# A change to a kernel

A Trainium2 kernel in raw Bass. Each change is traced through the code before it is run; then its result is given, and at the end why.

## The inputs

From the reference program:

~~~python
kernel_name = 'mk_seq_preln_d1_jaxref_r8_72e79f'
~~~

The reference program's inputs, by name, type and shape:

~~~text
L0_attn_x: float32 [2, 1024, 128]
L0_attn_W_attn: float32 [128, 384]
L0_attn_b_attn: float32 [384]
L0_attn_W_proj: float32 [128, 128]
L0_attn_b_proj: float32 [128]
L0_ffn_Wg: float32 [8, 128]
L0_ffn_W1: float32 [8, 512, 128]
L0_ffn_b1: float32 [8, 512]
L0_ffn_Wo: float32 [128, 256]
L0_ffn_bo: float32 [128]
~~~

## The kernel

This version passes the check below. Parts that the changes do not touch are left out, as marked.

~~~python
import concourse.bass as bass
from concourse import mybir
from contextlib import ExitStack
F32 = mybir.dt.float32
F32R = mybir.dt.float32r
BF16 = mybir.dt.bfloat16
U32 = mybir.dt.uint32
ALU = mybir.AluOpType
ACT = mybir.ActivationFunctionType
AX = mybir.AxisListType
P = 128
B, T, C = 2, 1024, 128
H, DH = 16, 8
WIN, POOLED, LEVELS = 64, 8, 4
NB = T // WIN
GH = 4
NG = H // GH
UNITS = B * NG
LK = LEVELS * POOLED
TT = T // P
SLOTS = 3
SR = SLOTS * GH * DH
E, HID = 8, 256
TOPK = 2
LN_EPS, GATE_EPS = 1e-5, 1e-9
QSCALE = 1.0 / float(DH) ** 0.5
MASKED = -1.0e30
PAD = WIN
C_IDENT = 0
C_BAND = C_IDENT + P
C_PADMASK = C_BAND + WIN
C_POOLW = C_PADMASK + NB * LK
C_DEN = C_POOLW + 1
# ... lines 34 to 41 stand in the diff
    c = np.zeros((P, C_COLS), np.float32)
# ... lines 43 to 50 left out
    for j in range(GH):
        c[j * LK:(j + 1) * LK, C_DEN + j * DH:C_DEN + (j + 1) * DH] = weight[:LK, None]
# ... lines 53 to 59 stand in the diff
    return c
GENERAL = {"bias", "xT", "qk", "kp", "v", "pv", "guard", "shiftT", "proj", "w1", "w2", "x2T", "gatelog", "hidT", "y"}
ACT_LAST = {"v", "hidT"}
# ... lines 63 to 123 stand in the diff
GEN = [s for s in SCHEDULE if s[0] in GENERAL]
# ... lines 125 to 127 left out
HID_BANKS = 5
# ... lines 129 to 134 stand in the diff
        def sb(name, shape, dt=F32):
            return ctx.enter_context(nc.sbuf_tensor(name, shape, dt))
        def sem(name):
            return ctx.enter_context(nc.semaphore(name))
        const = sb("const", [P, C_COLS])
# ... lines 140 to 146 stand in the diff
        bv_lo = sb("bv_lo", [2, C])
# ... lines 148 to 160 stand in the diff
        bproj_b = sb("bproj_b", [P, C])
        bo_b = sb("bo_b", [P, C])
        xT_hi = sb("xT_hi", [P, PAD + T], F32R)
        xT_lo = sb("xT_lo", [P, PAD + T], F32R)
        pool_sum = [sb(f"pool_sum{l}", [P, T // (POOLED << l)]) for l in range(LEVELS)]
        xpool = sb("xpool", [P, NB, LEVELS, POOLED])
        xpool_hi = sb("xpool_hi", [P, NB, LK], F32R)
        xpool_lo = sb("xpool_lo", [P, NB, LK], F32R)
        arena = sb("arena", [P, 4, T], F32R)
        q_hi, q_lo, k_hi, k_lo = (arena[:, n, :] for n in range(4))
        kpool = sb("kpool", [P, NB * LK])
        kpool_hi = sb("kpool_hi", [P, NB * LK], F32R)
        kpool_lo = sb("kpool_lo", [P, NB * LK], F32R)
        vwin = sb("vwin", [P, NB, C])
        vpool = sb("vpool", [P, NB, NG, WIN])
        qst = [sb(f"qst{i}", [P, T], F32R) for i in range(2)]
        qmk = [sb(f"qmk{i}", [P, GH, T], F32R) for i in range(2)]
        kst = [sb(f"kst{i}", [P, PAD + T], F32R) for i in range(2)]
        pks = sb("pks", [SR, NB * LK], F32R)
        pkm = [sb(f"pkm{i}", [P, NB, GH, LK], F32R) for i in range(2)]
# ... lines 181 to 189 left out
        mv = sb("mv", [P, TT, 2])
# ... lines 191 to 197 stand in the diff
        wo_raw = sb("wo_raw", [P, HID])
# ... lines 199 to 203 left out
        x2T = [(xT_hi, xT_lo), (kst[0], kst[1])]
# ... lines 205 to 218 left out
        yout = [sb(f"yout{i}", [P, C]) for i in range(2)]
# ... lines 220 to 229 stand in the diff
        gen_hi = sem("gen_hi")
        gen_dve = sem("gen_dve")
        gen_act = sem("gen_act")
        veps_ready, rstd_ready, xn_ready, ln2_ready = sem("veps_ready"), sem("rstd_ready"), sem("xn_ready"), sem("ln2_ready")
        xb_ready = sem("xb_ready")
        pool_ready, shift_ready = sem("pool_ready"), sem("shift_ready")
# ... lines 236 to 241 left out
        score_full, exp_done, out_done, norm_done, vaug_ready = (sem(n) for n in ("score_full", "exp_done", "out_done", "norm_done", "vaug_ready"))
        w1_fixed = sem("w1_fixed")
# ... lines 244 to 247 left out
        def wait_gen_done(eng, step):
            kind = step[0] in ACT_LAST
            n = sum((s[0] in ACT_LAST) == kind for s in GEN[:GEN_AT[step] + 1])
            eng.wait_ge(gen_act if kind else gen_dve, n)
        def wait_gen_full(eng, step):
            eng.wait_ge(gen_full, GEN_AT[step] + 1)
# ... lines 254 to 260 left out
        @block.sync
# ... lines 262 to 270 stand in the diff
            sp.dma_start(wo_raw[:, :], wo_d).then_inc(late_in, 16)
# ... lines 272 to 282 stand in the diff
                    sp.wait_ge(score_full, (u - 2) * SPU + 2)
                for n, src in enumerate((q_hi, q_hi, q_lo)):
# ... lines 285 to 290 stand in the diff
                for j in range(GH):
                    move(pkm[s][j:SR:GH, :, j, :], pks[j:SR:GH, :].rearrange("p (c k) -> p c k", k=LK)).then_inc(pkm_in[s], 16)
            def load_local(u):
                g, s = u % NG, u % 2
                rows = slice(g * GH * DH, (g + 1) * GH * DH)
                if u >= 2:
                    sp.wait_ge(score_full, (u - 1) * SPU)
                for n, src in enumerate((k_hi, k_lo, k_hi)):
                    move(kst[s][n * 32:(n + 1) * 32, PAD:], src[rows, :]).then_inc(kst_in[s], 16)
                wait_unit_loads(sp, u, QST)
                for j in range(GH):
                    move(qmk[s][j:SR:GH, j, :], qst[s][j:SR:GH, :]).then_inc(qmk_in[s], 16)
            def load_shift(u):
                s = u % 2
                wait_gen_done(sp, ("shiftT", u))
                for n, src in enumerate((nshift_hi, nshift_lo)):
                    move(qmk[s][SR + n:SR + n + 1, :, :].rearrange("p j (i q) -> p (j i) q", q=P), src[:, :])\
# ... lines 308 to 328 stand in the diff
            for i in range(2):
                sp.wait_ge(out_sent[i], 16 * B * TT // 2)
        @block.gpsimd
        def _(gp):
            steps = [0]
            def then(ins):
                steps[0] += 1
                ins.then_inc(pool_step, 1)
                gp.wait_ge(pool_step, steps[0])
            then(gp.memset(nhalf[:, :], -0.5))
            def rstd_of(n, cols):
# ... lines 340 to 346 stand in the diff
            def values_of(hu):
# ... lines 348 to 354 stand in the diff
                half = NB // 2
                for j in range(GH):
# ... lines 357 to 391 stand in the diff
            for step in SCHEDULE:
                if step[0] == "norm":
# ... lines 394 to 412 stand in the diff
                    gp.wait_ge(hid_done, t * E + e + 1)
                    if e > 1:
                        gp.wait_ge(acc_done, adds)
                    adds += 1
                    gp.tensor_tensor(gacc[t % 2][:, :], gacc[t % 2][:, :], gtmp[(adds - 1) % TMP_RING][:, :], ALU.add).then_inc(acc_done, 1)
        @block.scalar
        def _(act):
# ... lines 420 to 424 left out
            for step in SCHEDULE:
                kind = step[0]
                if kind == "xT":
# ... lines 428 to 434 stand in the diff
                    wait_gen_full(act, step)
                    if b:
                        wait_unit_loads(act, NG - 1, QST, KST)
                        wait_unit_loads(act, NG - 2, QST, KST)
                    act.activation(arena[:, 2 * t, 512 * n:512 * (n + 1)], gen_bank(step)[:, :], ACT.Identity,
                                   bias=bias_col[:, t:t + 1]).then_inc(gen_hi, 1)
                elif kind == "v":
                    _, b, n = step
# ... lines 443 to 450 stand in the diff
                    act.activation(w1T_hi[:, n, :], gen_bank(step)[:, :], ACT.Copy).then_inc(gen_hi, 1)
                elif kind == "x2T":
                    _, b, n = step
                    wait_gen_full(act, step)
                    act.activation(x2T[b][0][:, PAD + 512 * n:PAD + 512 * (n + 1)], gen_bank(step)[:, :], ACT.Copy).then_inc(gen_hi, 1)
                elif kind == "score":
# ... lines 457 to 463 left out
                    else:
                        if lo >= P_RING:
                            act.wait_ge(out_done, lo - P_RING + 1)
                        act.activation(prob[lo % P_RING][:, :, :, :],
# ... lines 468 to 473 stand in the diff
                elif kind == "hidden":
                    act.wait_ge(hid_full, hn + 1)
                    if hn == 0:
                        act.wait_ge(out_done, 8 * UNITS)
# ... lines 478 to 489 left out
        def _(dve):
            steps = [0]
            def then(ins):
# ... lines 493 to 547 stand in the diff
                if kind in GENERAL and kind not in ACT_LAST:
                    bk = gen_bank(step)
                    (wait_gen_hi if kind in ACT_FIRST else wait_gen_full)(dve, step)
# ... lines 551 to 567 stand in the diff
                        pair = pool_sum[l - 1][:, :].rearrange("p (a two) -> p a two", two=2)
                        then(dve.tensor_tensor(pool_sum[l][:, :], pair[:, :, 0], pair[:, :, 1], ALU.add))
# ... lines 570 to 579 stand in the diff
                                      xpool_hi[:, :, :].bitcast(F32), ALU.subtract).then_inc(pool_ready, 1)
                elif kind == "qk":
                    _, b, t, n = step
                    cols = slice(512 * n, 512 * (n + 1))
                    dve.scalar_tensor_tensor(arena[:, 2 * t + 1, cols], bk[:, :], bias_col[:, t:t + 1],
                                             arena[:, 2 * t, cols].bitcast(F32), ALU.add, ALU.subtract).then_inc(gen_dve, 1)
                elif kind == "kp":
                    b = step[1]
                    if b:
                        dve.wait_ge(pks_in, 48 * NG)
                    then(dve.scalar_tensor_tensor(kpool[:, :], bk[:, :], bias_col[:, 1:2], const[:, C_PADMASK:C_PADMASK + NB * LK],
                                                  ALU.add, ALU.mult))
# ... lines 592 to 605 stand in the diff
                    if u and m == 0:
# ... lines 607 to 621 left out
                elif kind == "shiftT":
                    u = step[1]
                    if u:
# ... lines 625 to 641 stand in the diff
                    dve.wait_ge(xb_ready, b + 1)
                    dve.tensor_tensor(xres[:, tiles, :], xres[:, tiles, :], bk[:, :].rearrange("p (t c) -> p t c", t=4), ALU.add)\
                       .then_inc(gen_dve, 1)
# ... lines 645 to 651 stand in the diff
                    dve.tensor_copy(woT[:, :, :], bk[:, 0:HID].rearrange("p (a c) -> p a c", a=2))
                    then(dve.tensor_copy(wgT[:, :], bk[:, HID:HID + E]))
                    then(dve.tensor_copy(wgT_hi[:, :], wgT[:, :]))
                    dve.tensor_tensor(wgT_lo[:, :], wgT[:, :], wgT_hi[:, :].bitcast(F32), ALU.subtract).then_inc(gen_dve, 1)
# ... lines 656 to 710 left out
        def _(pe):
            def split3(out, lhs, rhs, start=True, stop=True):
                pe.matmul(out, lhs[0], rhs[0], start=start, stop=False)
# ... lines 714 to 720 stand in the diff
                if kind in GENERAL:
                    bk = gen_bank(step)
                    n = GEN_AT[step]
# ... lines 724 to 740 stand in the diff
                    pe.wait_ge(pool_ready, step[1] + 1)
# ... lines 742 to 763 stand in the diff
                    for i in range(2):
# ... lines 765 to 767 left out
                elif kind == "shiftT":
                    pe.wait_ge(shift_ready, step[1] + 1)
# ... lines 770 to 776 stand in the diff
                        ins = pe.matmul(bk[:, i * C:(i + 1) * C], attT[:, t * P:(t + 1) * P], wproj[:, :], start=True, stop=True)
                elif kind == "w1":
                    pe.wait_ge(w1_fixed, step[1] + 1)
                    if step[1] == 0:
# ... lines 781 to 789 stand in the diff
                elif kind == "x2T":
                    _, b, n = step
                    pe.wait_ge(ln2_ready, 2 * b + n + 1)
# ... lines 793 to 834 left out
                elif kind == "out":
# ... lines 836 to 839 left out
                    if k % 4 == 0:
                        pe.wait_ge(vaug_ready, hu + 1)
# ... lines 842 to 848 stand in the diff
                        for j in range(GH):
                            pe.matmul(o, vaug[hu % 2][:, c % 8, j, :], prob[lo % P_RING][:, i, j, :], start=(j == 0), stop=False)
                        ins = pe.matmul(o, vpool[:, c, u % NG, :], probp[u % 2][:, c, :], start=False, stop=True)
                    ins.then_inc(out_done, 1)
# ... lines 853 to 873 left out
def kernel(**inputs):
# ... lines 875 to 879 left out
    for name in _INS:
        a = np.ascontiguousarray(inputs[name])
        arrays[name] = a
        args.append(nc.dram_tensor(name, a.shape, mybir.dt.from_np(a.dtype), kind="ExternalInput").ap())
    arrays["shape_constants"] = shape_constants(np)
    args.append(nc.dram_tensor("shape_constants", (P, C_COLS), F32, kind="ExternalInput").ap())
    args.append(nc.dram_tensor("out", (B, T, C), F32, kind="ExternalOutput").ap())
# ... lines 887 to 889 left out
~~~

## The check

Each version is built for the chip and then run in the instruction-level simulator with its race detector on. The run must end, and the outputs must be finite and agree with the reference within bounds. A version can fail by a data race, a semaphore race, a deadlock, NaN or inf, wrong values, a read of memory that it has not written, or a refusal by the build. The simulator fills memory that was never written with NaN and refuses most reads of bytes that still belong to an earlier tile.

## Change 1, to the kernel above

~~~diff
--- before.py
+++ after.py
@@ -34,8 +34,7 @@
 C_IOTA = C_DEN + GH * DH
 C_NONPAD = C_IOTA + E
 C_ONES = C_NONPAD + NB * LK
-C_FIRST = C_ONES + P
-C_SEL = C_FIRST + P
+C_SEL = C_ONES + P
 C_HEAD = C_SEL + 2
 C_COLS = C_HEAD + GH
 def shape_constants(np):
@@ -53,7 +52,6 @@
     c[:, C_IOTA:C_IOTA + E] = np.arange(E)
     c[0:2, C_NONPAD:C_NONPAD + NB * LK] = real
     c[0:2, C_ONES:C_ONES + P] = 1.0
-    c[0:2, C_FIRST + WIN:C_FIRST + P] = 1.0
     c[0, C_SEL], c[1, C_SEL + 1] = 1.0, 1.0
     for r in range(2 * GH):
         c[SR + r, C_HEAD + r % GH] = 1.0
@@ -63,61 +61,65 @@
 ACT_FIRST = {"xT", "qk", "w1", "x2T"}
 SPU = 2 + NB // 2
 def schedule():
-    s = [("bias",), ("ln1", 0), ("xT", 0, 0), ("xT", 0, 1), ("pool", 0)]
-    s += [("qk", 0, t, n) for t in range(2) for n in range(2)] + [("kp", 0), ("ln1", 1)]
-    s += [("v", 0, n) for n in range(4)] + [("pv", 0, n) for n in range(4)]
+    s = [("stat", 0, 0), ("weights",), ("apply", 0, 0), ("stat", 0, 1), ("xT", 0, 0), ("apply", 0, 1), ("bias",), ("xT", 0, 1)]
+    s += [("qk", 0, t, n) for t in range(2) for n in range(2)] + [("pool", 0), ("constants",), ("kp", 0)]
+    s += [("v", 0, 0), ("v", 0, 1), ("pv", 0)]
     s += [("guard", 0, m) for m in range(4)] + [("shift", 0), ("shiftT", 0)]
-    local = []
+    local, norms = [], []
+    def attend():
+        u, k = local.pop(0)
+        s.append(("out", u, k))
+        if k % 4 == 1 and norms:
+            s.append(norms.pop(0))
+        if k % 4 == 3:
+            norms.append(("norm", u, k // 4))
     for u in range(UNITS):
-        last_b0 = u == NG - 1
-        prep1 = [("xT", 1, 0), ("xT", 1, 1), ("pool", 1)] + [("qk", 1, t, n) for t in range(2) for n in range(2)] + [("kp", 1)]
+        last_b0, last = u == NG - 1, u == UNITS - 1
         for i in range(SPU):
             s.append(("score", u, i))
             if i >= 2:
                 local.append((u, i - 2))
             if len(local) > 2:
-                s.append(("out",) + local.pop(0))
-                if s[-1][2] % 4 == 3:
-                    s.append(("norm", s[-1][1], s[-1][2] // 4))
+                attend()
+            if u == 0:
+                s += {0: [("stat", 1, 0)], 1: [("apply", 1, 0)], 2: [("stat", 1, 1)], 3: [("apply", 1, 1)]}.get(i, [])
             if last_b0:
-                if i < 5:
-                    s += {0: prep1[0:2], 1: prep1[2:4], 2: prep1[4:5], 3: prep1[5:7], 4: prep1[7:8]}[i]
-            elif u + 1 < UNITS:
-                if 1 <= i <= 4:
-                    s.append(("guard", u + 1, i - 1))
-                if i == 4:
+                s += {0: [("xT", 1, 0), ("xT", 1, 1)], 1: [("qk", 1, 0, 0), ("qk", 1, 0, 1)], 2: [("qk", 1, 1, 0)],
+                      3: [("qk", 1, 1, 1), ("pool", 1)], 4: [("kp", 1)], 8: [("v", 1, 0)], 9: [("v", 1, 1)]}.get(i, [])
+            elif not last:
+                first = 4 if u == 0 else 1
+                if first <= i < first + 4:
+                    s.append(("guard", u + 1, i - first))
+                if i == first + 3:
                     s.append(("shift", u + 1))
-                if i == 6:
+                if i == first + 5:
                     s.append(("shiftT", u + 1))
-            if u == NG and i == 5:
-                s += [("ln2", 0, 0), ("ln2", 0, 1)]
-            if u == NG and i in (7, 8):
-                s.append(("x2T", 0, i - 7))
-            if u == UNITS - 2 and i == 8:
+            if u == NG:
+                s += {5: [("ln2", 0, 0)], 6: [("ln2", 0, 1)], 7: [("x2T", 0, 0)], 8: [("x2T", 0, 1)]}.get(i, [])
+            if u == NG + 1 and i == 8:
                 s.append(("w2",))
-            if u == UNITS - 1:
-                s += {1: [("gatelog", 0)], 2: [("gate", 0)]}.get(i, [])
-                if i >= 2:
-                    s.append(("w1", i - 2))
-        if last_b0 or u == UNITS - 1:
+            if u == NG + 2:
+                s += {7: [("gatelog", 0)], 8: [("gate", 0)]}.get(i, [])
+            if last and i >= 1:
+                s += [("w1", i - 1)] if i < E else [("w1", E - 1)] if i == E else []
+        if last_b0 or last:
             while local:
-                s.append(("out",) + local.pop(0))
-                if s[-1][2] % 4 == 3:
-                    s.append(("norm", s[-1][1], s[-1][2] // 4))
+                attend()
+            s += norms
+            norms.clear()
+            s += [("div", u // NG, 0), ("div", u // NG, 1)]
         if last_b0:
-            s += [("guard", u + 1, m) for m in range(4)] + [("shift", u + 1)]
-            s += [("v", 1, n) for n in range(4)] + [("shiftT", u + 1)] + [("pv", 1, n) for n in range(4)]
-            s += [("proj", 0, 0), ("proj", 0, 1)]
-    s += [("proj", 1, 0), ("proj", 1, 1)]
-    extra = {(0, 0): [("ln2", 1, 0)], (0, 2): [("ln2", 1, 1)], (1, 4): [("x2T", 1, 0)], (1, 6): [("x2T", 1, 1)],
-             (2, 1): [("gatelog", 1)], (2, 3): [("gate", 1)]}
+            s += [("guard", u + 1, m) for m in range(4)] + [("shift", u + 1), ("pv", 1)]
+            s += [("shiftT", u + 1), ("proj", 0, 0), ("proj", 0, 1)]
+    extra = {(0, 4): [("proj", 1, 0)], (0, 5): [("proj", 1, 1)], (1, 0): [("ln2", 1, 0)], (1, 2): [("ln2", 1, 1)],
+             (1, 5): [("x2T", 1, 0)], (2, 0): [("x2T", 1, 1)], (2, 2): [("gatelog", 1)], (2, 4): [("gate", 1)]}
     for t in range(B * TT):
         for e in range(E):
             s.append(("hidden", t, e))
             s += extra.get((t, e), [])
-            if t and e == 2:
+            if t and e == 3:
                 s.append(("hidT", t - 1))
-            if t and e == 4:
+            if t and e == 5:
                 s.append(("y", t - 1))
     return s + [("hidT", B * TT - 1), ("y", B * TT - 1)]
 SCHEDULE = schedule()
@@ -129,6 +131,7 @@
 P_RING = 4
 SIG_RING = 3
 TMP_RING = 4
+STAGES = 4
 def build(nc, x_d, wattn_d, battn_d, wproj_d, bproj_d, wg_d, w1_d, b1_d, wo_d, bo_d, const_d, out_d):
     ctx = ExitStack()
     with ctx:
@@ -140,7 +143,7 @@
         ident = const[:, C_IDENT:C_IDENT + P]
         ident_bf = sb("ident_bf", [P, P], BF16)
         band_bf = sb("band_bf", [P, WIN], BF16)
-        rows2 = sb("rows2", [2, NB * LK + 2 * P], F32R)
+        rows2 = sb("rows2", [2, NB * LK + P], F32R)
         bv2 = sb("bv2", [2, C], F32R)
         bv_raw = sb("bv_raw", [2, C])
         bv_hi = sb("bv_hi", [2, C], F32R)
@@ -148,13 +151,13 @@
         xres = sb("xres", [P, B * TT, C])
         xnorm = sb("xnorm", [P, B * TT, C])
         attT = sb("attT", [P, T])
-        rden = sb("rden", [P, 4 * P])
+        denom = sb("denom", [P, T])
         wattn = attT[:, 0:3 * C]
         wqkv = attT[:, 3 * C:6 * C]
         wqkv_hi = sb("wqkv_hi", [P, 3 * C], F32R)
         wqkv_lo = sb("wqkv_lo", [P, 3 * C], F32R)
-        bias_row = rden[0:1, 0:3 * C]
-        b1_rows = rden[0:4 * E, 3 * C:4 * C]
+        bias_row = denom[0:1, 0:3 * C]
+        b1_rows = denom[0:4 * E, 3 * C:4 * C]
         bias_perm = attT[0:1, 6 * C:8 * C]
         bias_col = sb("bias_col", [P, 2])
         wproj = sb("wproj", [P, C])
@@ -191,7 +194,8 @@
         veps = sb("veps", [P, TT])
         rstd = sb("rstd", [P, TT])
         nhalf = sb("nhalf", [P, TT])
-        w1_stage = [xpool[:, :, :, :].rearrange("p (t a) l k -> p t (a l k)", t=4), kpool[:, :].rearrange("p (t c) -> p t c", t=4)]
+        w1_stage = [xpool[:, :, :, :].rearrange("p (t a) l k -> p t (a l k)", t=4), kpool[:, :].rearrange("p (t c) -> p t c", t=4),
+                    xnorm[:, 0:4, :], xnorm[:, 4:8, :]]
         b1_col = sb("b1_col", [P, 4 * E])
         w1T_hi = qmk[0][:, :, :].rearrange("p a (b n) -> p (a b) n", b=2)
         w1T_lo = arena[:, :, :].rearrange("p a (b n) -> p (a b) n", b=2)
@@ -220,10 +224,12 @@
         bank = [ctx.enter_context(nc.psum_tensor(f"bank{i}", [P, 512], F32)) for i in range(8)]
         def gen_bank(step):
             return bank[5 + GEN_AT[step] % GEN_BANKS]
-        x_in = [sem(f"x_in{b}") for b in range(B)]
+        x_in = [sem(f"x_in{b}") for b in range(3)]
         const_in, wattn_in, late_in = sem("const_in"), sem("wattn_in"), sem("late_in")
-        w1_in = [sem(f"w1_in{i}") for i in range(2)]
+        w1_in = [sem(f"w1_in{i}") for i in range(STAGES)]
         cst_ready = sem("cst_ready")
+        xt_ready = sem("xt_ready")
+        div_done = sem("div_done")
         zero_ready = sem("zero_ready")
         wqkv_ready = sem("wqkv_ready")
         gen_full = sem("gen_full")
@@ -262,9 +268,9 @@
         def _(sp):
             xv = x_d.rearrange("b (t p) c -> b p t c", p=P)
             sp.dma_start(xres[:, 0:TT // 2, :], xv[0, :, 0:TT // 2, :]).then_inc(x_in[0], 16)
-            sp.dma_start(xres[:, TT // 2:TT, :], xv[0, :, TT // 2:TT, :]).then_inc(x_in[0], 16)
             sp.dma_start(const[:, :], const_d).then_inc(const_in, 16)
-            sp.dma_start(xres[:, TT:2 * TT, :], xv[1]).then_inc(x_in[1], 16)
+            sp.dma_start(xres[:, TT // 2:TT, :], xv[0, :, TT // 2:TT, :]).then_inc(x_in[1], 16)
+            sp.dma_start(xres[:, TT:2 * TT, :], xv[1]).then_inc(x_in[2], 16)
             sp.dma_start(wproj[:, :], wproj_d).then_inc(late_in, 16)
             sp.dma_start(bproj_b[:, :], bproj_d.partition_broadcast(P)).then_inc(late_in, 16)
             sp.dma_start(bo_b[:, :], bo_d.partition_broadcast(P)).then_inc(late_in, 16)
@@ -272,11 +278,12 @@
             sp.dma_start(wg_raw[:, :], wg_d).then_inc(late_in, 16)
             def move(dst, src):
                 return sp.dma_start(dst.bitcast(F32), src.bitcast(F32))
+            def load_w1(n):
+                sp.dma_start(w1_stage[n % STAGES], w1_d[n].rearrange("(t p) c -> p t c", p=P)).then_inc(w1_in[n % STAGES], 16)
             def load_stacks(u):
                 b, g, s = u // NG, u % NG, u % 2
                 rows = slice(g * GH * DH, (g + 1) * GH * DH)
-                wait_gen_done(sp, ("qk", b, 1, 1))
-                wait_gen_done(sp, ("kp", b))
+                wait_gen_done(sp, ("qk", b, 0, 1))
                 if u < 2:
                     sp.wait_ge(zero_ready, 1 + u)
                 else:
@@ -285,6 +292,7 @@
                     move(qst[s][n * 32:(n + 1) * 32, :], src[rows, :]).then_inc(qst_in[s], 16)
                 if u:
                     wait_unit_loads(sp, u - 1, PKM)
+                wait_gen_done(sp, ("kp", b))
                 for n, src in enumerate((kpool_hi, kpool_lo, kpool_hi)):
                     move(pks[n * 32:(n + 1) * 32, :], src[rows, :]).then_inc(pks_in, 16)
                 sp.wait_ge(pks_in, 48 * (u + 1))
@@ -308,21 +316,27 @@
                       .then_inc(shift_in[s], 16)
                     move(qst[s][SR + n * GH:SR + (n + 1) * GH, :].rearrange("p (i q) -> p i q", q=P), src[:, :])\
                       .then_inc(shift_in[s], 16)
-            load_stacks(0)
             for u in range(UNITS):
-                load_local(u)
-                if u + 1 < UNITS and u + 1 != NG:
-                    load_stacks(u + 1)
-                load_shift(u)
-                if u + 1 == NG:
-                    load_stacks(u + 1)
+                if u % NG == 0:
+                    load_stacks(u)
+                    load_local(u)
+                if (u + 1) % NG:
+                    if u:
+                        load_stacks(u + 1)
+                    load_shift(u)
+                    if u == 0:
+                        load_stacks(u + 1)
+                    load_local(u + 1)
+                else:
+                    load_shift(u)
                 if u == NG:
-                    wait_gen_full(sp, ("pv", 1, 3))
-                    for i in range(2):
-                        sp.dma_start(w1_stage[i], w1_d[i].rearrange("(t p) c -> p t c", p=P)).then_inc(w1_in[i], 16)
-            for n in range(2, E):
-                wait_gen_done(sp, ("w1", n - 2))
-                sp.dma_start(w1_stage[n % 2], w1_d[n].rearrange("(t p) c -> p t c", p=P)).then_inc(w1_in[n % 2], 16)
+                    wait_gen_full(sp, ("pv", 1))
+                    wait_gen_full(sp, ("x2T", 0, 1))
+                    for i in range(STAGES):
+                        load_w1(i)
+            for n in range(STAGES, E):
+                wait_gen_done(sp, ("w1", n - STAGES))
+                load_w1(n)
             for t in range(B * TT):
                 wait_gen_done(sp, ("y", t))
                 sp.dma_start(out_d[t // TT, (t % TT) * P:(t % TT + 1) * P, :], yout[t % 2][:, :]).then_inc(out_sent[t % 2], 16)
@@ -340,7 +354,7 @@
                 gp.wait_ge(veps_ready, n)
                 gp.tensor_tensor(rstd[:, cols], veps[:, cols], nhalf[:, cols], ALU.pow).then_inc(rstd_ready, 1)
             def add_bproj(b):
-                gp.wait_ge(xn_ready, b + 1)
+                gp.wait_ge(xn_ready, 2 * (b + 1))
                 gp.wait_ge(late_in, 80)
                 gp.tensor_tensor(xres[:, b * TT:(b + 1) * TT, :], xres[:, b * TT:(b + 1) * TT, :],
                                  bproj_b[:, :].unsqueeze(1).broadcast_to([P, TT, C]), ALU.add).then_inc(xb_ready, 1)
@@ -348,7 +362,7 @@
                 u, h = hu // 2, hu % 2
                 b, g = u // NG, u % NG
                 if hu == 0 or hu == UNITS:
-                    for n in range(4):
+                    for n in range(2):
                         wait_gen_done(gp, ("v", b, n))
                 if hu >= 2:
                     gp.wait_ge(out_done, 4 * (hu - 1))
@@ -357,35 +371,38 @@
                     c0 = (g * GH + j) * DH
                     ins = gp.tensor_copy(vaug[hu % 2][:, :, j, j * DH:(j + 1) * DH], vwin[:, h * half:(h + 1) * half, c0:c0 + DH])
                 ins.then_inc(vaug_ready, 1)
-            for i in range(2):
-                gp.memset(kst[i][:, :].bitcast(F32), 0.0)
-                gp.memset(pkm[i][:, :, :, :].bitcast(F32), 0.0)
-                then(gp.memset(qmk[i][:, :, :].bitcast(F32), 0.0))
-                if i == 0:
-                    gp.wait_ge(const_in, 16)
+            def blank_keys(i):
+                then(gp.memset(pkm[i][:, :, :, :].bitcast(F32), 0.0))
+                then(gp.memset(kst[i][:, 0:PAD].bitcast(F32), 0.0))
                 then(gp.memset(kst[i][SR:SR + 2, :].bitcast(F32), 1.0))
                 for j in range(GH):
-                    ins = gp.tensor_copy(pkm[i][SR:SR + 2 * GH, :, j, :],
-                                         const[SR:SR + 2 * GH, C_HEAD + j:C_HEAD + j + 1].unsqueeze(2).broadcast_to([2 * GH, NB, LK]))
-                ins.then_inc(zero_ready, 1)
+                    then(gp.tensor_copy(pkm[i][SR:SR + 2 * GH, :, j, :],
+                                        const[SR:SR + 2 * GH, C_HEAD + j:C_HEAD + j + 1].unsqueeze(2).broadcast_to([2 * GH, NB, LK])))
+            def blank_queries(i):
+                gp.memset(qmk[i][:, :, :].bitcast(F32), 0.0).then_inc(zero_ready, 1)
                 gp.wait_ge(zero_ready, i + 1)
-                if i == 0:
-                    rstd_of(1, slice(0, TT))
-            rstd_of(2, slice(0, TT))
+            gp.wait_ge(const_in, 16)
+            blank_keys(0)
+            rstd_of(1, slice(0, TT // 2))
+            rstd_of(2, slice(0, TT // 2))
+            blank_queries(0)
+            then(gp.memset(vwin[0:WIN, 0, :], 0.0))
             for i in range(2):
                 then(gp.memset(vaug[i][:, :, :, :], 0.0))
                 for j in range(GH):
                     ins = gp.memset(vaug[i][:, :, j, 32 + j * DH:32 + (j + 1) * DH], 1.0)
                 then(ins)
+                if i == 0:
+                    blank_keys(1)
+                    blank_queries(1)
             add_bproj(0)
-            add_bproj(1)
             values_of(0)
             values_of(1)
-            n_ln2 = 0
+            n_ln = 2
             def fix_w1(n):
-                st = w1_stage[n % 2]
+                st = w1_stage[n % STAGES]
                 wait_gen_done(gp, ("bias",))
-                gp.wait_ge(w1_in[n % 2], 16 * (n // 2 + 1))
+                gp.wait_ge(w1_in[n % STAGES], 16 * (n // STAGES + 1))
                 then(gp.tensor_tensor(st[:, :, 0:C - 1], st[:, :, 0:C - 1], st[:, :, C - 1:C].broadcast_to([P, 4, C - 1]), ALU.subtract))
                 gp.tensor_copy(st[:, :, C - 1:C], b1_col[:, 4 * n:4 * n + 4].unsqueeze(2)).then_inc(w1_fixed, 1)
             adds = 0
@@ -394,19 +411,26 @@
                     hu = 2 * step[1] + step[2]
                     if hu + 2 < 2 * UNITS and hu + 2 != UNITS and hu + 2 != UNITS + 1:
                         values_of(hu + 2)
-                elif step == ("v", 1, 3):
+                elif step == ("apply", 1, 1):
+                    n_ln += 1
+                    rstd_of(n_ln, slice(0, TT // 2))
+                    add_bproj(1)
+                elif step == ("apply", 1, 0):
+                    n_ln += 1
+                    rstd_of(n_ln, slice(0, TT // 2))
+                elif step == ("v", 1, 1):
                     values_of(UNITS)
                     values_of(UNITS + 1)
                 elif step[0] == "ln2":
-                    n_ln2 += 1
-                    rstd_of(2 + n_ln2, slice(0, TT // 2))
+                    n_ln += 1
+                    rstd_of(n_ln, slice(0, TT // 2))
                 elif step[0] == "w2":
                     gp.wait_ge(late_in, 80)
                     then(gp.tensor_tensor(wg_raw[:, 0:C - 1], wg_raw[:, 0:C - 1], wg_raw[:, C - 1:C].broadcast_to([E, C - 1]), ALU.subtract))
                     then(gp.memset(wg_raw[:, C - 1:C], 0.0))
-                    fix_w1(0)
-                    fix_w1(1)
-                elif step[0] == "w1" and step[1] >= 2:
+                    for n in range(STAGES):
+                        fix_w1(n)
+                elif step[0] == "w1" and step[1] >= STAGES:
                     fix_w1(step[1])
                 elif step[0] == "hidden" and step[2] > 0:
                     _, t, e = step
@@ -428,7 +452,7 @@
                     _, b, n = step
                     wait_gen_full(act, step)
                     if b:
-                        wait_gen_full(act, ("pv", 0, 3))
+                        wait_gen_full(act, ("pv", 0))
                     act.activation(xT_hi[:, PAD + 512 * n:PAD + 512 * (n + 1)], gen_bank(step)[:, :], ACT.Copy).then_inc(gen_hi, 1)
                 elif kind == "qk":
                     _, b, t, n = step
@@ -443,8 +467,11 @@
                     wait_gen_full(act, step)
                     if b:
                         act.wait_ge(vaug_ready, UNITS)
-                    act.activation(vwin[:, 4 * n:4 * n + 4, :], gen_bank(step)[:, :].rearrange("p (w c) -> p w c", w=4), ACT.Copy)\
-                       .then_inc(gen_act, 1)
+                    full = gen_bank(step)[:, :].rearrange("p (w c) -> p w c", w=4)
+                    act.activation(vwin[:, 8 * n + 1:8 * n + 8:2, :], full, ACT.Copy)
+                    act.activation(vwin[WIN:P, 8 * n:8 * n + 7:2, :], full[0:WIN], ACT.Copy)
+                    k = 4 if n == 0 else 3
+                    act.activation(vwin[0:WIN, 8 * n + 2:8 * n + 2 * k + 1:2, :], full[WIN:P, 0:k, :], ACT.Copy).then_inc(gen_act, 1)
                 elif kind == "w1":
                     n = step[1]
                     wait_gen_full(act, step)
@@ -468,6 +495,14 @@
                                        bank[sc % SCORE_BANKS][:, :].rearrange("p (c j q) -> p c j q", c=2, j=GH), ACT.Exp).then_inc(exp_done, 1)
                         lo += 1
                     sc += 1
+                elif kind == "norm":
+                    _, u, h = step
+                    hu, rows, cols = 2 * u + h, slice(32 * (u % NG), 32 * (u % NG + 1)), slice(512 * h, 512 * (h + 1))
+                    act.wait_ge(out_done, 4 * (hu + 1))
+                    if u == NG and h == 0:
+                        wait_gen_full(act, ("proj", 0, 1))
+                    act.activation(attT[rows, cols], bank[3 + hu % 2][0:32, :], ACT.Copy)
+                    act.activation(denom[rows, cols], bank[3 + hu % 2][32:64, :], ACT.Copy).then_inc(norm_done, 1)
                 elif kind == "gate":
                     act.wait_ge(gsub_ready, step[1] + 1)
                     act.activation(gexp[:, :, :], gexp[:, :, :], ACT.Exp).then_inc(gexp_ready, 1)
@@ -493,55 +528,53 @@
                 steps[0] += 1
                 ins.then_inc(dve_step, 1)
                 dve.wait_ge(dve_step, steps[0])
-            def layer_norm(tiles, sem_out, last_one):
-                k = len(tiles)
+            def statistics(tiles):
                 if lns[0]:
-                    dve.wait_ge(xn_ready, min(lns[0], B))
-                if lns[0] > B:
-                    dve.wait_ge(ln2_ready, lns[0] - B)
+                    dve.wait_ge(xn_ready, min(lns[0], 2 * B))
+                if lns[0] > 2 * B:
+                    dve.wait_ge(ln2_ready, lns[0] - 2 * B)
                 for i, t in enumerate(tiles):
                     ins = dve.bn_stats(stats[:, i, :], xres[:, t, :])
                 then(ins)
-                for i in range(k):
+                for i in range(len(tiles)):
                     ins = dve.bn_aggr(mv[:, i, :], stats[:, i, :])
                 then(ins)
-                dve.tensor_scalar(veps[:, 0:k], mv[:, 0:k, 1], LN_EPS, None, ALU.add).then_inc(veps_ready, 1)
+                dve.tensor_scalar(veps[:, 0:len(tiles)], mv[:, 0:len(tiles), 1], LN_EPS, None, ALU.add).then_inc(veps_ready, 1)
                 lns[0] += 1
+            def normalise(tiles):
                 dve.wait_ge(rstd_ready, lns[0])
                 for i, t in enumerate(tiles):
                     ins = dve.tensor_scalar(xnorm[:, t, :], xres[:, t, :], mv[:, i, 0:1], rstd[:, i:i + 1], ALU.subtract, ALU.mult)
-                if last_one:
-                    then(ins)
-                    ins = dve.memset(xnorm[:, tiles[0]:tiles[-1] + 1, C - 1:C], 1.0)
-                ins.then_inc(sem_out, 1)
+                return ins
+            def tiles_of(b, n):
+                return range(b * TT + 4 * n, b * TT + 4 * n + 4)
             lns = [0]
-            dve.memset(xT_hi[:, 0:PAD].bitcast(F32), 0.0)
-            dve.memset(xT_lo[:, 0:PAD].bitcast(F32), 0.0)
-            then(dve.memset(xpool[:, :, :, :], 0.0))
-            dve.wait_ge(wattn_in, 64)
             def by_d(ap):
                 return ap.rearrange("p (g j d) -> p g d j", g=NG, j=GH)
             def by_row(ap):
                 return ap.rearrange("p (g d j) -> p g d j", g=NG, j=GH)
-            dve.tensor_scalar(by_row(bias_perm[:, 0:C]), by_d(bias_row[:, 0:C]), QSCALE, None, ALU.mult)
-            dve.tensor_copy(by_row(bias_perm[:, C:2 * C]), by_d(bias_row[:, C:2 * C]))
-            dve.tensor_scalar(by_row(wqkv[:, 0:C]), by_d(wattn[:, 0:C]), QSCALE, None, ALU.mult)
-            dve.tensor_copy(by_row(wqkv[:, C:2 * C]), by_d(wattn[:, C:2 * C]))
-            then(dve.tensor_copy(wqkv[:, 2 * C:3 * C], wattn[:, 2 * C:3 * C]))
-            then(dve.tensor_copy(wqkv_hi[:, :], wqkv[:, :]))
-            dve.tensor_tensor(wqkv_lo[:, :], wqkv[:, :], wqkv_hi[:, :].bitcast(F32), ALU.subtract)
-            dve.wait_ge(const_in, 16)
-            dve.tensor_copy(ident_bf[:, :], ident)
-            dve.tensor_copy(band_bf[:, :], const[:, C_BAND:C_BAND + WIN])
-            dve.tensor_copy(rows2[:, :], const[0:2, C_NONPAD:C_NONPAD + NB * LK + 2 * P])
-            dve.tensor_copy(vpool[:, :, :, 32:64].rearrange("p c g d -> p (c g) d"),
-                            const[:, C_DEN:C_DEN + 32].unsqueeze(1).broadcast_to([P, NB * NG, 32]))
-            dve.memset(vpool[:, :, :, 0:32].rearrange("p c g d -> p (c g) d"), 0.0)
-            then(dve.tensor_copy(bv_hi[:, :], bv_raw[:, :]))
-            then(dve.tensor_tensor(bv_lo[:, :], bv_raw[:, :], bv_hi[:, :].bitcast(F32), ALU.subtract))
-            then(dve.tensor_scalar(bv_lo[:, :], bv_lo[:, :], const[0:2, C_SEL + 1:C_SEL + 2], None, ALU.mult))
-            dve.scalar_tensor_tensor(bv2[:, :], bv_hi[:, :].bitcast(F32), const[0:2, C_SEL:C_SEL + 1], bv_lo[:, :], ALU.mult, ALU.add)\
-               .then_inc(wqkv_ready, 1)
+            def weights():
+                dve.memset(xT_hi[:, 0:PAD].bitcast(F32), 0.0)
+                dve.memset(xT_lo[:, 0:PAD].bitcast(F32), 0.0)
+                dve.wait_ge(wattn_in, 64)
+                dve.tensor_scalar(by_row(bias_perm[:, 0:C]), by_d(bias_row[:, 0:C]), QSCALE, None, ALU.mult)
+                dve.tensor_copy(by_row(bias_perm[:, C:2 * C]), by_d(bias_row[:, C:2 * C]))
+                dve.tensor_scalar(by_row(wqkv[:, 0:C]), by_d(wattn[:, 0:C]), QSCALE, None, ALU.mult)
+                dve.tensor_copy(by_row(wqkv[:, C:2 * C]), by_d(wattn[:, C:2 * C]))
+                then(dve.tensor_copy(wqkv[:, 2 * C:3 * C], wattn[:, 2 * C:3 * C]))
+                then(dve.tensor_copy(wqkv_hi[:, :], wqkv[:, :]))
+                dve.tensor_tensor(wqkv_lo[:, :], wqkv[:, :], wqkv_hi[:, :].bitcast(F32), ALU.subtract).then_inc(wqkv_ready, 1)
+            def constants():
+                dve.wait_ge(const_in, 16)
+                dve.tensor_copy(ident_bf[:, :], ident)
+                dve.tensor_copy(band_bf[:, :], const[:, C_BAND:C_BAND + WIN])
+                dve.tensor_copy(rows2[:, :], const[0:2, C_NONPAD:C_NONPAD + NB * LK + P])
+                then(dve.tensor_copy(bv_hi[:, :], bv_raw[:, :]))
+                then(dve.tensor_tensor(bv_lo[:, :], bv_raw[:, :], bv_hi[:, :].bitcast(F32), ALU.subtract))
+                then(dve.tensor_scalar(bv_lo[:, :], bv_lo[:, :], const[0:2, C_SEL + 1:C_SEL + 2], None, ALU.mult))
+                dve.scalar_tensor_tensor(bv2[:, :], bv_hi[:, :].bitcast(F32), const[0:2, C_SEL:C_SEL + 1], bv_lo[:, :], ALU.mult, ALU.add)\
+                   .then_inc(cst_ready, 1)
+            then(dve.memset(xpool[:, :, :, :], 0.0))
             hn = 0
             for step in SCHEDULE:
                 kind = step[0]
@@ -551,17 +584,24 @@
                 if kind == "bias":
                     dve.tensor_copy(bias_col[:, :], bk[:, 0:2])
                     dve.tensor_copy(b1_col[:, :], bk[:, P:P + 4 * E]).then_inc(gen_dve, 1)
-                elif kind == "ln1":
-                    b = step[1]
-                    dve.wait_ge(x_in[b], 32 if b == 0 else 16)
-                    layer_norm(list(range(b * TT, (b + 1) * TT)), xn_ready, False)
+                elif kind == "weights":
+                    weights()
+                elif kind == "constants":
+                    constants()
+                elif kind == "stat":
+                    _, b, n = step
+                    dve.wait_ge(x_in[n if b == 0 else 2], 16)
+                    statistics(tiles_of(b, n))
+                elif kind == "apply":
+                    normalise(tiles_of(*step[1:])).then_inc(xn_ready, 1)
                 elif kind == "xT":
                     _, b, n = step
                     if b:
                         dve.wait_ge(pool_ready, b)
                     cols = slice(PAD + 512 * n, PAD + 512 * (n + 1))
-                    dve.tensor_reduce(pool_sum[0][:, 64 * n:64 * (n + 1)], bk[:, :].rearrange("p (a k) -> p a k", k=POOLED), AX.X, ALU.add)
-                    dve.tensor_tensor(xT_lo[:, cols], bk[:, :], xT_hi[:, cols].bitcast(F32), ALU.subtract).then_inc(gen_dve, 1)
+                    dve.tensor_tensor(xT_lo[:, cols], bk[:, :], xT_hi[:, cols].bitcast(F32), ALU.subtract).then_inc(xt_ready, 1)
+                    dve.tensor_reduce(pool_sum[0][:, 64 * n:64 * (n + 1)], bk[:, :].rearrange("p (a k) -> p a k", k=POOLED), AX.X, ALU.add)\
+                       .then_inc(gen_dve, 1)
                 elif kind == "pool":
                     wait_gen_done(dve, ("xT", step[1], 1))
                     for l in range(1, LEVELS):
@@ -570,10 +610,10 @@
                     for l in range(LEVELS):
                         rep = 1 << l
                         n = NB // rep - 1
-                        for r in range(rep):
-                            ins = dve.tensor_scalar(xpool[:, rep + r:NB:rep, l, :],
-                                                    pool_sum[l][:, 0:n * POOLED].rearrange("p (a k) -> p a k", k=POOLED),
-                                                    1.0 / (POOLED * rep), None, ALU.mult)
+                        ins = dve.tensor_scalar(xpool[:, rep:NB, l, :].rearrange("p (a r) k -> p a r k", r=rep),
+                                                pool_sum[l][:, 0:n * POOLED].rearrange("p (a k) -> p a k", k=POOLED)
+                                                .unsqueeze(2).broadcast_to([P, n, rep, POOLED]),
+                                                1.0 / (POOLED * rep), None, ALU.mult)
                     then(ins)
                     then(dve.tensor_copy(xpool_hi[:, :, :], xpool[:, :, :, :].rearrange("p c l k -> p c (l k)")))
                     dve.tensor_tensor(xpool_lo[:, :, :], xpool[:, :, :, :].rearrange("p c l k -> p c (l k)"),
@@ -592,14 +632,19 @@
                     then(dve.tensor_copy(kpool_hi[:, :], kpool[:, :]))
                     dve.tensor_tensor(kpool_lo[:, :], kpool[:, :], kpool_hi[:, :].bitcast(F32), ALU.subtract).then_inc(gen_dve, 1)
                 elif kind == "pv":
-                    _, b, n = step
+                    b = step[1]
                     if b:
                         dve.wait_ge(out_done, 8 * NG)
-                    for j in range(GH):
-                        rows = slice(j * LK, (j + 1) * LK)
-                        ins = dve.tensor_scalar(vpool[rows, 4 * n:4 * n + 4, :, j * DH:(j + 1) * DH],
-                                                bk[0:LK, :].rearrange("p (c g x) -> p c g x", c=4, g=NG)[:, :, :, j * DH:(j + 1) * DH],
-                                                const[0:LK, C_POOLW:C_POOLW + 1], None, ALU.mult)
+                    else:
+                        dve.tensor_copy(vpool[:, :, :, 32:64].rearrange("p c g d -> p (c g) d"),
+                                        const[:, C_DEN:C_DEN + 32].unsqueeze(1).broadcast_to([P, NB * NG, 32]))
+                        then(dve.memset(vpool[:, :, :, 0:32].rearrange("p c g d -> p (c g) d"), 0.0))
+                    for ci in range(4):
+                        src = slice(ci * LK, (ci + 1) * LK)
+                        for j in range(GH):
+                            ins = dve.tensor_scalar(vpool[j * LK:(j + 1) * LK, ci:NB:4, :, j * DH:(j + 1) * DH],
+                                                    bk[src, :].rearrange("p (c g x) -> p c g x", c=4, g=NG)[:, :, :, j * DH:(j + 1) * DH],
+                                                    const[src, C_POOLW:C_POOLW + 1], None, ALU.mult)
                     ins.then_inc(gen_dve, 1)
                 elif kind == "guard":
                     _, u, m = step
@@ -625,17 +670,12 @@
                         wait_unit_loads(dve, u - 1, SHIFT)
                     then(dve.tensor_copy(nshift_hi[:, :], bk[0:GH * TT, 0:P]))
                     dve.tensor_tensor(nshift_lo[:, :], bk[0:GH * TT, 0:P], nshift_hi[:, :].bitcast(F32), ALU.subtract).then_inc(gen_dve, 1)
-                elif kind == "norm":
-                    _, u, h = step
-                    hu, g = 2 * u + h, u % NG
-                    ob = bank[3 + hu % 2]
-                    dve.wait_ge(out_done, 4 * (hu + 1))
-                    if hu:
-                        dve.wait_ge(norm_done, hu)
-                    then(dve.reciprocal(rden[0:32, :], ob[32:64, :]))
-                    if u == NG and h == 0:
-                        wait_gen_full(dve, ("proj", 0, 1))
-                    dve.tensor_tensor(attT[32 * g:32 * (g + 1), 512 * h:512 * (h + 1)], ob[0:32, :], rden[0:32, :], ALU.mult).then_inc(norm_done, 1)
+                elif kind == "div":
+                    _, b, h = step
+                    cols = slice(512 * h, 512 * (h + 1))
+                    dve.wait_ge(norm_done, 2 * NG * b + 2 * NG - 1 + h)
+                    then(dve.reciprocal(denom[:, cols], denom[:, cols]))
+                    dve.tensor_tensor(attT[:, cols], attT[:, cols], denom[:, cols], ALU.mult).then_inc(div_done, 1)
                 elif kind == "proj":
                     _, b, n = step
                     tiles = slice(b * TT + 4 * n, b * TT + 4 * n + 4)
@@ -645,7 +685,9 @@
                 elif kind == "ln2":
                     _, b, n = step
                     wait_gen_done(dve, ("proj", b, n))
-                    layer_norm(list(range(b * TT + 4 * n, b * TT + 4 * n + 4)), ln2_ready, True)
+                    statistics(tiles_of(b, n))
+                    then(normalise(tiles_of(b, n)))
+                    dve.memset(xnorm[:, b * TT + 4 * n:b * TT + 4 * n + 4, C - 1:C], 1.0).then_inc(ln2_ready, 1)
                 elif kind == "w1":
                     dve.tensor_tensor(w1T_lo[:, step[1], :], bk[:, :], w1T_hi[:, step[1], :].bitcast(F32), ALU.subtract).then_inc(gen_dve, 1)
                 elif kind == "w2":
@@ -714,7 +756,6 @@
                 pe.matmul(out, lhs[0], rhs[1], start=False, stop=False)
                 return pe.matmul(out, lhs[1], rhs[0], start=False, stop=stop)
             wq, wk, wv = (tuple(w[:, t * C:(t + 1) * C] for w in (wqkv_hi, wqkv_lo)) for t in range(3))
-            pe.wait_ge(wqkv_ready, 1)
             sc = lo = hn = 0
             for step in SCHEDULE:
                 kind = step[0]
@@ -724,17 +765,20 @@
                     if n >= GEN_BANKS:
                         wait_gen_done(pe, GEN[n - GEN_BANKS])
                 if kind == "bias":
+                    pe.wait_ge(wqkv_ready, 1)
                     for t in range(2):
                         ins = pe.matmul(bk[:, t:t + 1], bias_perm[0:1, t * C:(t + 1) * C], const[0:1, C_ONES:C_ONES + 1], start=True, stop=True)
                     ins = pe.transpose(bk[:, P:P + 4 * E], b1_rows, ident[0:4 * E, 0:4 * E])
                 elif kind == "xT":
                     _, b, n = step
-                    pe.wait_ge(xn_ready, b + 1)
+                    pe.wait_ge(xn_ready, 2 * b + n + 1)
+                    if b == n == 0:
+                        pe.wait_ge(const_in, 16)
                     for i in range(4):
                         ins = pe.transpose(bk[:, i * P:(i + 1) * P], xnorm[:, b * TT + 4 * n + i, :], ident)
                 elif kind == "qk":
                     _, b, t, n = step
-                    wait_gen_done(pe, ("xT", b, n))
+                    pe.wait_ge(xt_ready, 2 * b + n + 1)
                     cols = slice(PAD + 512 * n, PAD + 512 * (n + 1))
                     ins = split3(bk[:, :], (wq, wk)[t], (xT_hi[:, cols], xT_lo[:, cols]))
                 elif kind == "kp":
@@ -742,22 +786,20 @@
                     ins = split3(bk[:, :], wk, tuple(x[:, :, :].rearrange("p c k -> p (c k)") for x in (xpool_hi, xpool_lo)))
                 elif kind == "v":
                     _, b, n = step
-                    wait_gen_done(pe, ("xT", b, 1))
+                    pe.wait_ge(cst_ready, 1)
+                    pe.wait_ge(xt_ready, 2 * b + n + 1)
                     for i in range(4):
-                        c = 4 * n + i
-                        rows = slice(c * WIN, c * WIN + P)
+                        t = 4 * n + i
+                        rows = slice(PAD + t * P, PAD + (t + 1) * P)
                         out = bk[:, i * C:(i + 1) * C]
                         split3(out, (xT_hi[:, rows], xT_lo[:, rows]), wv, stop=False)
-                        one = NB * LK + (0 if c else P)
-                        ins = pe.matmul(out, rows2[:, one:one + P], bv2[:, :], start=False, stop=True)
+                        ins = pe.matmul(out, rows2[:, NB * LK:NB * LK + P], bv2[:, :], start=False, stop=True)
                 elif kind == "pv":
-                    _, b, n = step
-                    pe.wait_ge(pool_ready, b + 1)
+                    b = step[1]
                     for i in range(4):
-                        c = 4 * n + i
-                        out = bk[0:LK, i * C:(i + 1) * C]
-                        split3(out, (xpool_hi[:, c, :], xpool_lo[:, c, :]), wv, stop=False)
-                        ins = pe.matmul(out, rows2[:, c * LK:(c + 1) * LK], bv2[:, :], start=False, stop=True)
+                        out = bk[:, i * C:(i + 1) * C]
+                        split3(out, tuple(x[:, 4 * i:4 * i + 4, :].rearrange("p c k -> p (c k)") for x in (xpool_hi, xpool_lo)), wv, stop=False)
+                        ins = pe.matmul(out, rows2[:, 4 * i * LK:4 * (i + 1) * LK], bv2[:, :], start=False, stop=True)
                 elif kind == "guard":
                     _, u, m = step
                     wait_unit_loads(pe, u, QST, PKM)
@@ -770,7 +812,7 @@
                     ins = pe.transpose(bk[0:GH * TT, 0:P], nshift[:, :, :].rearrange("p j i -> p (j i)"), ident)
                 elif kind == "proj":
                     _, b, n = step
-                    pe.wait_ge(norm_done, 2 * NG * (b + 1))
+                    pe.wait_ge(div_done, 2 * b + n + 1)
                     pe.wait_ge(late_in, 80)
                     for i in range(4):
                         t = 4 * n + i
@@ -781,9 +823,9 @@
                         wait_unit_loads(pe, UNITS - 1, QST, KST)
                         wait_unit_loads(pe, UNITS - 2, QST, KST)
                     for i in range(4):
-                        ins = pe.transpose(bk[:, i * P:(i + 1) * P], w1_stage[step[1] % 2][:, i, :], ident)
+                        ins = pe.transpose(bk[:, i * P:(i + 1) * P], w1_stage[step[1] % STAGES][:, i, :], ident)
                 elif kind == "w2":
-                    pe.wait_ge(w1_fixed, 2)
+                    pe.wait_ge(w1_fixed, STAGES)
                     for i in range(2):
                         pe.transpose(bk[:, i * P:(i + 1) * P], wo_raw[:, i * P:(i + 1) * P], ident)
                     ins = pe.transpose(bk[:, HID:HID + E], wg_raw[:, :], ident[0:E, 0:E])
@@ -842,7 +884,7 @@
                         if hu >= 2:
                             pe.wait_ge(norm_done, hu - 1)
                     if k == 0 and u % NG == 0:
-                        wait_gen_done(pe, ("pv", u // NG, 3))
+                        wait_gen_done(pe, ("pv", u // NG))
                     for i in range(2):
                         c = 2 * k + i
                         o = ob[0:64, (c % 8) * WIN:(c % 8 + 1) * WIN]
~~~

### Trace

1. Hunks in order.
- Constants: `C_FIRST` goes, `C_SEL` moves down by P.
- Schedule: `ln1` becomes `stat`/`apply` per half batch; `weights`, `constants` and `div` are steps; `v` has 2 steps, `pv` 1; norms are delayed; `proj(1,*)` moves into the hidden phase.
- Buffers: `rows2` loses P columns; `rden` becomes `denom` [P,T]; w1 stages go from 2 to 4, using `xnorm[:, 0:8]`.
- Semaphores: `x_in` 3, `w1_in` 4, `xt_ready`, `div_done`.
- SP: load order, a `qk` wait narrowed to t=0, w1 waits.
- Pool: blanking split up, rstd per half, add_bproj and fix_w1 moved.
- ACT: `v` writes three pieces; `norm` copies to `attT` and `denom`.
- DVE: weights/constants, pool by broadcast, `pv`, `div`, `ln2`.
- PE: new waits, `v` by 128 tokens, `pv` with 128 rows.

2. `v` indices. PE tile t=4n+i covers windows 2t and 2t+1. `vwin[:, 8n+1:8n+8:2]` takes c=1,3,5,7 for n=0: both halves. `vwin[WIN:P, 8n:8n+7:2]` from `full[0:WIN]` gives windows 0,2,4,6 their own tokens. `8n+2:8n+2k+1:2` gives 2,4,6,8 for n=0 and 10,12,14 for n=1 (k=3), with the previous window's tokens. Window 0's lower half has Pool's `then(gp.memset(vwin[0:WIN, 0, :], 0.0))`, which precedes `values_of(0)`. Every slot is written. ScalarE is strict FIFO, and the last activation carries `gen_act`.

3. `pv`. Block i holds windows 4i..4i+3, so row ci*32+k is window 4i+ci. DVE writes `vpool[j*LK.., ci:NB:4]`; i=2, ci=1 lands at c=9. Correct. PSUM is the input and SBUF the output; the scalar starts at the input's partition. The constant needs C_POOLW on rows 0..127; its line is left out, though `weight[:LK]` slices a longer vector. The denominator columns and the memset precede the scaling, and `constants` waited on `const_in`.

4. Pool broadcast: NB-rep = n*rep (rep=4: 12 = 3*4), and index rep+a*rep+r takes pool a, as before. Dimensions p,a,r,k match on both sides.

5. Layer-norm counters. DVE runs `stat(0,0)` (veps 1), `weights`, `apply(0,0)` (rstd 1, xn 1), then `stat(0,1)`, which waits xn_ready 1. Pool serves rstd 1 and 2 before its loop, 3 and 4 at `apply(1,*)`, 5 onward at `ln2`. `statistics` for the second ln2 waits ln2_ready 5-4=1. Could Pool overwrite `rstd` while apply reads it? veps_ready n+1 follows the xn_ready wait, so no. `add_bproj(1)` waits xn_ready 4.

6. Startup. PE `xT(0,0)` waits xn_ready 1 and const_in. `bias` waits wqkv_ready, whose increment follows bias_perm and the `wattn_in` 64 wait. `qk` waits xt_ready 2b+n+1, after both xT_hi and xT_lo. `v` waits cst_ready 1, covering rows2, bv2, ident_bf and band_bf. `pv` loses its pool_ready wait; `kp`, earlier in PE order, still has it.

7. SP order: stacks0, local0, shift0, stacks1, local1; stacks2, shift1, local2; stacks3, shift2, local3; shift3; stacks4, local4, stacks5, shift4, local5, then w1. guard(1) needs stacks1, which needs zero_ready 2; Pool reaches that without any value step. local2 waits score_full 10, and unit 0 needs stacks0, local0 and shift0, with stacks1 for guard(1) ahead of its last scores, all issued before local2. shiftT(5) waits for shift 4, present. x2T(0,1) at u=4, i=8 needs guard(5), hence stacks5, issued before. w2 needs w1_fixed 4, after SP's loads. No cycle shows.

8. Does the narrower `qk` wait let SP read k early? `load_stacks` reads only q before `wait_gen_done(sp, ("kp", b))`; kp follows both t=1 steps, and local comes after stacks. Ordered.

9. w1 stages 2 and 3 sit on xnorm[0:8]. The last readers are x2T(0,0) and (0,1), which SP waits for; ln2(1,*) writes tiles 8..15. Reloads wait w1(n-4), and w1_in reaches 16*(n//4+1). w1(0) writes qmk[0] while unit 7 uses qmk[1]; PE waits the QST/KST loads of units 6 and 7 before arena is overwritten.

10. norm(hu) is popped at k=1 of hu+1, or flushed by `s += norms` at the end of a batch, so PE's `norm_done >= hu-1` at hu has its producer earlier in the schedule. `div(b,0)` waits 8b+7, which covers every even half; `div(b,1)` waits 8b+8. The first batch-1 norm waits full of `proj(0,1)`, itself after div_done 2. The aliases bias_row and b1_rows are read before any out_done. values_of(7) follows norm(2,1) at u=3, i=5, so ACT's vaug_ready 8 in v(1,0) at i=8 can be met.

11. kst is zeroed only in columns 0:PAD; rows 98..127 beyond that stay unwritten, since SR=96 and loads fill rows 0..95, ones fill 96..97. Would a score read them? The score operands are left out. qst has rows 104..127 unwritten even before the change, so at least its matmuls are limited in rows. A full-height kst operand would be a read of memory that was never written; the printed lines do not show one.

12. Removed wait: PE formerly met `pe.wait_ge(norm_done, 2 * NG * (b + 1))` = 16 in proj(1,*) before any hidden matmul. Now proj(1,0) comes after hidden(0,4). With HID_BANKS = 5, hidden may enter banks 3 and 4, which ACT still copies in norm(7,0) and norm(7,1). Ordering then depends on a norm_done wait in the hidden branch, left out. This is an open risk of a PSUM race, not a shown fault.

13. Hidden phase. ln2(1,0) at (1,0): Pool has only earlier adds before its rstd, and DVE produced those hid_done values. x2T(1,*) overwrites kst after all scores in PE order. proj(1,n) waits div_done 3 and 4, whose div steps precede hidden on DVE.

14. Space: denom adds 2 KiB, while const and rows2 each give back 512 bytes; growth is about 1 KiB per partition.

15. No printed line shows a certain fault. The riskiest new access is hidden into banks 3 and 4 beside ACT's last norms, then the unblanked kst rows; both turn on unchanged lines not printed. Among printed accesses the riskiest is the load over xnorm, closed by `wait_gen_full(sp, ("x2T", 0, 1))`. The forecast is a pass, with a race as the main alternative.

Verdict before the run: it passes the check (chance of passing: 68 in 100).

### Result

The version failed with a data race.

~~~text
RaceCondition: Single-core race (core 0)
READ(bias_col) without proper synchronization with prior op WRITE(bias_col) which is DVE instruction #39, but this READ is only synchronized with DVE instructions through #38.
Prior Instruction I-1718 : DVE TensorCopy wait:S[gen_full]>=2 out=[dt.float32@bias_col_set:[[2, 128], [1, 2]]] in=[dt.float32@bank6_set:[[512, 128], [1, 2]]] 
Current Instruction I-871 : ACT Activation wait:S[gen_full]>=4 out=[dt.float32r@arena_set:[[4096, 128], [1, 512]]] in=[dt.float32@bank5_set:[[512, 128], [1, 512]], dt.float32@bias_col_set:[[2, 128], [1, 1]], 1, 0] func=ActivationFunctionType.Identity  update:S[gen_hi]++1
~~~

## Trying a fix

ACT I-871 reads `bias_col` for `qk(0,0,0)` after `gen_full` >= 4. DVE instruction #39, I-1718, writes it in the `bias` step after `gen_full` >= 2. The new GENERAL order is `xT(0,0)`, `bias`, `xT(0,1)`, `qk(0,0,0)`. PE's `qk` formerly waited for `xT` on `gen_dve`, with `bias` scheduled earlier, so its `gen_full` implied the copy. Now it waits for `xt_ready` 1 and for the bank's former user, `xT(0,0)`; both precede `bias` on DVE. The `xn_ready` 2 wait of `xT(0,1)` covers only `apply(0,1)`, which directly precedes #39. The reader needs `gen_dve` >= 2. Waiting in ACT's `qk` branch supplies it without delaying PE, and `gen_hi` carries it back to DVE's own `bias_col` reads. Pool's `fix_w1` already waits for `bias`.

~~~diff
--- before.py
+++ after.py
@@ -461,4 +461,5 @@
                         wait_unit_loads(act, NG - 1, QST, KST)
                         wait_unit_loads(act, NG - 2, QST, KST)
+                    wait_gen_done(act, ("bias",))
                     act.activation(arena[:, 2 * t, 512 * n:512 * (n + 1)], gen_bank(step)[:, :], ACT.Identity,
                                    bias=bias_col[:, t:t + 1]).then_inc(gen_hi, 1)
~~~

`wait_gen_done` counts `xT(0,0)` and `bias`, so ACT waits for `gen_dve` >= 2, whose second increment follows the `bias_col` copy. DVE reaches `bias` without needing any `qk` result, so no cycle arises, and no space is added. The remaining risk is a later fault that this race hid: hidden matmuls entering banks 3 and 4 beside ACT's last norms, or `kst` rows no longer blanked. Both depend on lines not printed, so a pass is likelier but not certain. Chance of passing: 72 in 100.

The patched version passed the check.

The run confirms that the read of `bias_col` is ordered and that no hidden fault showed; the patched version was not run on a chip. The patch cures the fault and keeps the whole change. It orders ACT's first `qk` activation after DVE's bias step, as the read of `bias_col` requires; for later `qk` steps the wait asks for a count already reached. The same wait in PE's `qk` branch would have ordered the read too, but the matmul does not read `bias_col`.

## Why change 1 failed

The rule is in the Trainium skill's architecture page: engines run in parallel and are ordered only by semaphores. In the passing kernel `wait_gen_done(pe, ("xT", b, n))` demanded a `gen_dve` count that included bias, which came first in the schedule. A chip has the same hazard, with stale bias in `q_hi` possible.

The trace in hindsight. Step 6 missed the fault. It closed `qk` with the sentence, true in itself, "`qk` waits xt_ready 2b+n+1, after both xT_hi and xT_lo", checking only the matmul's operands. ACT's `bias=bias_col[:, t:t + 1]` and DVE's `dve.tensor_copy(bias_col[:, :], bk[:, 0:2])` are both printed. The move of bias behind xT(0,0) alone was enough to remove the order for `qk(0,0,0)`: in the new order the old `wait_gen_done(pe, ("xT", 0, 0))` would ask only for `gen_dve` 1, which does not imply the copy either. Step 15 repeated the miss: "No printed line shows a certain fault" is false, and the riskiest printed access was this read of `bias_col`, not the load over xnorm.

Step 8 examined a narrowed `qk` wait, but SP's, and never asked about ACT's reads. Step 10 followed `bias_row` and `b1_rows`, which feed the bias step (`bias_row` through `bias_perm`), without following its output `bias_col`.

The open risks of steps 11 and 12, unblanked `kst` rows and hidden matmuls beside ACT's last norms, sit in code that the patched version keeps; its simulator run reported neither. The recounted slices, semaphore values and space of steps 2 to 5, 7 and 14 stand.

To carry over. When steps are reordered under a cumulative counter, or a wait on it is replaced by a narrower semaphore, list every earlier write that the old count covered and check each reader downstream on other engines, activation bias operands included.
